# A change to a kernel

A Trainium2 kernel in Tile. Each change is traced through the code before it is run; then its result is given, and at the end why.

## The inputs

From the reference program:

~~~python
kernel_name = 'mk_gnn_preln_d1_gnn_r8_e85c33'
_drawn_inputs = setup_inputs
def setup_inputs(seed: int=0):
    np.random.seed(seed)
    _w = jnp.asarray
    def _rec_inputs():
        import jax
        import jax.numpy as jnp
        _gk = jax.random.key(seed)
        x = -6.415e-05 + 1 * jax.random.normal(jax.random.fold_in(_gk, 1), (1250, 1024), jnp.float32)
        src = jax.random.randint(jax.random.fold_in(_gk, 2), (20000,), 0, 1250, jnp.int32)
        dst = jax.random.randint(jax.random.fold_in(_gk, 3), (20000,), 0, 1250, jnp.int32)
        _o = jnp.argsort(dst, stable=True)
        src = src[_o]
        dst = dst[_o]
        edge_type_8 = jax.random.randint(jax.random.fold_in(_gk, 12), (20000,), 0, 8, jnp.int32)
        return (x, src, dst, edge_type_8)
    x, src, dst, edge_type_8 = _rec_inputs()
    def _L0_gnn_setup():
        import jax, jax.numpy as jnp
        import numpy as np
        N, D, R, E = (1250, 1024, 8, 10000)
        def _rgcn(x, edge_index, edge_type, weight, root, bias):
            src, dst = (edge_index[0], edge_index[1])
            msgs = x[src]
            out = x @ root + bias
            n = x.shape[0]
            for r in range(weight.shape[0]):
                mask = (edge_type == r).astype(x.dtype)
                sums = jax.ops.segment_sum(msgs * mask[:, None], dst, num_segments=n)
                cnt = jax.ops.segment_sum(mask, dst, num_segments=n)
                mean = sums / jnp.maximum(cnt, 1.0)[:, None]
                out = out + mean @ weight[r]
            return out
        key = jax.random.key(seed)
        ks = jax.random.split(key, 8)
        s = 1.0 / np.sqrt(D)
        x = jax.random.normal(ks[0], (N, D), dtype=jnp.float32)
        edge_index = jax.random.randint(ks[1], (2, E), 0, N, dtype=jnp.int64)
        edge_type = jax.random.randint(ks[2], (E,), 0, R, dtype=jnp.int64)
        weight = jax.random.normal(ks[3], (R, D, D), dtype=jnp.float32) * s
        root = jax.random.normal(ks[4], (D, D), dtype=jnp.float32) * s
        bias = jnp.zeros((D,), dtype=jnp.float32)
        w_gate = jax.random.normal(ks[5], (2 * D, D), dtype=jnp.float32) * (1.0 / np.sqrt(2 * D))
        b_gate = jnp.zeros((D,), dtype=jnp.float32)
        return {'x': x, 'edge_index': edge_index, 'edge_type': edge_type, 'weight': weight, 'root': root, 'bias': bias, 'w_gate': w_gate, 'b_gate': b_gate}
    _L0_gnn_all = _L0_gnn_setup()
    _L0_gnn_in = {k: v for k, v in _L0_gnn_all.items() if k in ('weight', 'root', 'bias', 'w_gate', 'b_gate')}
    del _L0_gnn_all
    return {'x': x, 'src': src, 'dst': dst, 'edge_type_8': edge_type_8, 'L0_gnn_weight': _L0_gnn_in['weight'], 'L0_gnn_root': _L0_gnn_in['root'], 'L0_gnn_bias': _L0_gnn_in['bias'], 'L0_gnn_w_gate': _L0_gnn_in['w_gate'], 'L0_gnn_b_gate': _L0_gnn_in['b_gate']}
def setup_inputs(seed=0):
    import zlib
    import numpy as np
    out = dict(_drawn_inputs(seed))
    spreads = {'L0_gnn_bias': (0.0, 0.1), 'L0_gnn_b_gate': (0.0, 0.1)}
    factors = {}
    for name, (base, spread) in spreads.items():
        noise = np.random.default_rng([zlib.crc32(name.encode()), seed]).standard_normal(out[name].shape)
        drawn = base * np.exp(spread * noise) if base else spread * noise
        out[name] = jnp.asarray(drawn.astype(out[name].dtype))
    for name, factor in factors.items():
        out[name] = (out[name] * factor).astype(out[name].dtype)
    return out
~~~

## The kernel

This version passes the check below. Parts that the changes do not touch are left out, as marked.

~~~python
from contextlib import ExitStack
from itertools import zip_longest
import concourse.bass as bass
import concourse.tile as tile
from concourse import mybir
from concourse.masks import make_identity
from concourse._compat import with_exitstack
# ... lines 8 to 13 stand in the diff
EPS = 1e-5
@with_exitstack
def tile_rgcn_highway(
    ctx: ExitStack,
    tc: tile.TileContext,
    x: bass.AP,
    src: bass.AP,
    dst: bass.AP,
    etype: bass.AP,
    weight: bass.AP,
    root: bass.AP,
    bias: bass.AP,
    w_gate: bass.AP,
    b_gate: bass.AP,
    out: bass.AP,
):
    nc = tc.nc
    eng = mybir.EngineType
    ctx.enter_context(tc.manual_schedule(
        engines={eng.PE, eng.DVE, eng.Activation, eng.Pool, eng.SP}))
    P = 128
    N, D = x.shape
    R = weight.shape[0]
    E = src.shape[0]
    KC = D // P
    KQ = KC // 2
    Q = D // 2
    H = Q // 2
    ND = -(-N // P)
    NP = ND // 2
    NCH = -(-E // P)
    EL = E - (NCH - 1) * P
    G = 2
    R0 = (0, 5, R)
    K = ((28, 14, 13, 12, 11, 10, 9, 8, 7, 6), (20, 10, 8, 7, 7, 6, 5, 5, 4, 3))
    EARLY = 3
    SLOTS = max(max(k) for k in K)
    MORE = 4
    KEYS = ND * P
    NHI = G * ND
    FAR = 1 << 20
    CG = 4
    AT = 4
    GOT = 5
    UB = 4
    LATE = 4
    IDLE = 12
    A11, A12, A22, S1, S2, S3, S4 = range(7)
    A21 = S3
    no_wait = mybir.DependencyQuery.ANY_SYNC
    def nrows(d):
        return min(P, N - d * P)
    def block(d):
        return slice(d * P, d * P + nrows(d))
    def nedges(c):
        return P if c < NCH - 1 else EL
    const = ctx.enter_context(tc.tile_pool(name="const", bufs=1))
    keep = ctx.enter_context(tc.tile_pool(name="keep", bufs=1))
    wpool = ctx.enter_context(tc.tile_pool(name="wpool", bufs=1))
    rows = ctx.enter_context(tc.tile_pool(name="rows", bufs=4))
    dram = ctx.enter_context(tc.tile_pool(name="dram", bufs=1, space=bass.MemoryType.DRAM))
    psum = ctx.enter_context(tc.tile_pool(name="psum", bufs=1, space=bass.MemoryType.PSUM))
    h_dram = dram.tile([N, D], F32, name="h_dram")
    u_dram = [dram.tile([N, D], F32, name=f"u_dram{g}") for g in range(G - 1)]
    hr_dram = dram.tile([N, D], F32, name="hr_dram")
    z_dram = dram.tile([N, D], F32, name="z_dram")
    xh_dram = dram.tile([N, D], F32, name="xh_dram")
    last_dram = dram.tile([N, D], F32, name="last_dram")
    keys_dram = dram.tile([NCH * P], I32, name="keys_dram")
    los_dram = dram.tile([NCH * P], I32, name="los_dram")
    y = [dram.tile([(R0[g + 1] - R0[g]) * N, D], F32, name=f"y{g}") for g in range(G)]
    table = dram.tile([G * KEYS * SLOTS, 1], I32, name="table")
    table_more = dram.tile([G * KEYS * MORE, 1], I32, name="table_more")
    edges_dram = dram.tile([3, P, NCH], F32, name="edges_dram")
    val_dram = dram.tile([G, KEYS], F32, name="val_dram")
    node_dram = [dram.tile([KEYS, 1], I32, name=f"node_dram{g}") for g in range(G)]
    def bank():
        return psum.tile([P, 512], F32, name="ps", bufs=4)
    def lead():
        return psum.tile([P, 512], F32, name="ps_b", bufs=2)
    wbuf = [wpool.tile([P, KQ, Q], F32, name=f"w{i}") for i in range(9)]
    class Factors:
        def __init__(self, w, old=None):
            self.w, self.old = w, old
        def load(self, i, j, to, queue=None, k=slice(0, KQ)):
# ... lines 99 to 103 left out
        def load_first(self, k=slice(0, KQ)):
# ... lines 105 to 116 left out
            self.of = {A11: p["b11"], A12: p["b21"], S4: p["b22"], S1: p["t1"], S2: p["t2"],
                       S3: p["t3"], A22: p["t4"]}
# ... lines 119 to 137 left out
    class Second:
        def __init__(self, f, i):
# ... lines 140 to 149 left out
            self.a11, self.a12, self.a21, self.a22 = [
                h_op[i + o][:, A12, k:k + 2] for o in (0, 1) for k in (0, 2)]
# ... lines 152 to 155 left out
        def left(self):
            nc.vector.tensor_add(self.s1, self.a21, self.a22)
            nc.vector.tensor_sub(self.s2, self.s1, self.a11)
# ... lines 159 to 165 left out
        def first(self):
            self.b, self.c = [bank()[:, :H] for _ in range(2)]
            self.add(self.b, self.a11, self.b11, True)
            nc.scalar.copy(self.p1_p6[:, :H], self.b)
            self.add(self.c, self.s1, self.t1, True)
            nc.scalar.copy(self.p5, self.c)
        def sixth(self):
            self.add(self.b, self.s2, self.t2)
            nc.scalar.copy(self.p1_p6[:, H:], self.b)
            self.add(self.c, self.s4, self.b22)
        def seventh(self):
            self.add(self.b, self.s3, self.t3)
            nc.scalar.copy(self.p7, self.b)
# ... lines 179 to 193 left out
    class Third:
        def __init__(self, f, i, room):
# ... lines 196 to 198 left out
            self.a11, self.a12, self.a21, self.a22 = [
                h_op[i + o][:, S4, k:k + 2] for o in (0, 1) for k in (0, 2)]
# ... lines 201 to 204 left out
            nc.vector.tensor_sub(self.s2, self.s1, self.a11)
            nc.vector.tensor_sub(self.t2, self.b22, self.t1)
        def next_sums(self):
            nc.vector.tensor_sub(self.s1, self.a11, self.a21)
            nc.vector.tensor_sub(self.t1, self.b22, self.b12)
            nc.vector.tensor_sub(self.s2, self.a12, self.s2)
            nc.vector.tensor_sub(self.t2, self.b21, self.t2)
        def hold(self):
            self.c0 = psum.tile([P, CG, P], F32, name="ps_n", bufs=1).rearrange("p c k -> p (c k)")
            return self.c0
        def second(self, c):
            Second.add(self, c[:, :H], self.a12, self.b21)
        def first(self, p):
            self.b = psum.tile([P, CG, P], F32, name="ps_q", bufs=1).rearrange(
                "p c k -> p (c k)")[:, :H]
            self.c = bank()[:, :H]
            self.p = p
            Second.add(self, self.b, self.a11, self.b11, True)
            nc.scalar.copy(self.p[:, :H], self.b)
            Second.add(self, self.c, self.s1, self.t1, True)
            Second.add(self, self.b, self.s2, self.t2)
            nc.scalar.copy(self.p[:, H:], self.b)
        def last(self, c):
            Second.add(self, self.b, self.s1, self.t1)
            Second.add(self, self.c0[:, H:], self.s2, self.b22)
            Second.add(self, c[:, :H], self.a22, self.t2)
        def first_to(self, to):
            nc.vector.tensor_add(to, to, self.p)
            nc.vector.tensor_add(to[:, H:], to[:, H:], self.c)
        def fifth_to(self, to):
            nc.vector.tensor_add(to[:, H:], to[:, H:], self.c)
        def last_to(self, to, to1, c):
            nc.vector.tensor_add(to, to, self.c0)
            nc.vector.tensor_add(to1, to1, c)
            nc.vector.tensor_add(to1.rearrange("p (a n) -> p a n", a=2),
                                 to1.rearrange("p (a n) -> p a n", a=2),
                                 self.b[:, None, :].to_broadcast([P, 2, H]))
    class First:
        def __init__(self, f, i, room, p5):
            b = f.place["b11"]
            self.b11, self.b12, self.b21, self.b22 = [
                b[:, k:k + 2, c:c + H] for k in (0, 2) for c in (0, H)]
            self.a11, self.a12, self.a21, self.a22 = [
                h_op[i + o][:, A11, k:k + 2] for o in (0, 1) for k in (0, 2)]
            self.t1, self.t2, self.s1, self.s2 = room
            self.p5 = p5
        def sums(self):
            Third.sums(self)
        def next_sums(self):
            Third.next_sums(self)
        def early(self):
            self.to0 = lead()
            self.x, y = bank()[:, :H], bank()[:, :H]
            Second.add(self, self.x, self.a11, self.b11, True)
            nc.scalar.copy(self.to0[:, :H], self.x)
            Second.add(self, y, self.s1, self.t1, True)
            nc.scalar.copy(self.p5, y)
            Second.add(self, self.to0[:, :H], self.a12, self.b21)
            Second.add(self, self.x, self.s2, self.t2)
            nc.vector.tensor_add(self.to0[:, H:], self.x, self.p5)
        def late(self):
            self.to1 = lead()
            Second.add(self, self.x, self.s1, self.t1)
            nc.scalar.copy(self.to1.rearrange("p (a n) -> p a n", a=2),
                           self.x[:, None, :].to_broadcast([P, 2, H]))
            Second.add(self, self.to0[:, H:], self.s2, self.b22)
            Second.add(self, self.to1[:, :H], self.a22, self.t2)
            return self.to0
        def fifth_to(self):
            nc.vector.tensor_add(self.to1[:, H:], self.to1[:, H:], self.p5)
    def transposed(aop, part, of, n, relu=False):
        for half, to in enumerate(((A11, A12), (A21, A22))[part]):
            p = bank().rearrange("p (k f) -> p k f", k=KQ)
            for i in range(KQ):
                k = KQ * half + i
                nc.tensor.transpose(p[:, i, :n], of[:n, k * P:(k + 1) * P], ident[:n, :n])
            to_n, p_n = aop[:, to, :, :n], p[:, :, :n]
            if half and relu:
                nc.vector.tensor_scalar_max(to_n, p_n, 0.0)
            elif half:
# ... lines 285 to 290 stand in the diff
        for k in parts:
            to, add, a, b = ((S1, True, A21, A22), (S2, False, S1, A11), (S4, False, A12, S2),
                             (S3, False, A11, A21))[k]
            (nc.vector.tensor_add if add else nc.vector.tensor_sub)(aop[:, to], aop[:, a],
                                                                     aop[:, b])
    def product(aop, w, to, between=lambda j: None, last=None, pieces=1, whole=True,
                fill=None, second=None, third=None, inner=None, first=None, early=None, own=(),
                aside=None, head=False, lone=False):
        c11, c12 = to[0][:, :Q], to[0][:, Q:]
        c21, c22 = to[1][:, :Q], to[1][:, Q:]
        step = [0]
        def add(b, i, fresh=False, at=slice(0, Q), ks=range(KQ)):
            for k in ks:
                nc.tensor.matmul(b[:, at], aop[:, i, k, :], w.of[i][:, k, at],
                                 start=(fresh and k == 0), stop=(k == KQ - 1),
                                 skip_group_check=True)
        def done():
            between(step[0])
            step[0] += 1
        def filled(name):
            if fill and name in fill and fill[name]():
                done()
        def p3():
            add(c, S4)
            if third:
                third(c)
            else:
                nc.vector.tensor_add(c12, c12, c)
            done()
            filled("third")
        def p7():
            d = c21 if third is None else aside()
            add(b, S3)
            nc.scalar.copy(d, b)
            nc.vector.tensor_add(c22, c if lone else c22, d)
            done()
            filled("seventh")
            return d
        def held(name):
            if name not in own:
                return bank()
            return psum.tile([P, CG, P], F32, name=name, bufs=1).rearrange("p c k -> p (c k)")
        def p2(a=None):
            if a is None:
                a = held("ps_q")
                add(a, A12, True)
            else:
                add(a, A12, ks=range(KQ // 2, KQ))
            nc.vector.tensor_add(c11, c11, a)
            done()
        def p1():
            if first is None:
                b = lead()
                add(b, A11, True)
            else:
                b = first.late() if head else first.to1
            nc.scalar.copy(c11, b)
            done()
            filled("first")
            return b
        def p5(c=None):
            if c is None:
                c = inner.hold() if inner and inner.holds else held("ps_n")
                add(c, S1, True)
            else:
                add(c, S1, ks=range(KQ // 2, KQ))
            if not lone:
                nc.scalar.copy(c22, c)
            done()
            filled("fifth")
            return c
        if first and head and early is None and "first" not in fill:
            c = inner.hold() if inner else bank()
            add(c, S1, True, ks=range(KQ // 2))
            b = p1()
            p5(c)
        elif first and head:
            c = p5()
            b = p1()
        else:
# ... lines 371 to 376 left out
        nc.scalar.copy(c12, b)
        done()
        filled("sixth")
        if lone:
            a = held("ps_q")
            add(a, A12, True, ks=range(KQ // 2))
            p7()
            p2(a)
        elif whole and not third:
# ... lines 386 to 389 left out
        else:
# ... lines 391 to 401 left out
            elif not early and not head:
# ... lines 403 to 405 left out
        if lone:
            add(b, A22)
            nc.scalar.copy(c21, b)
            done()
            p3()
        elif pieces == 1:
            add(b, A22)
            if last:
                last(b, 0)
            else:
                nc.scalar.copy(c21, b)
        else:
            for j in reversed(range(pieces)):
                at = slice(j * Q // pieces, (j + 1) * Q // pieces)
                b = bank()
                add(b, A22, True, at)
# ... lines 422 to 445 left out
    def step(s, i, between=lambda j: None, second=None):
        two = paired(s, i)
        if (s, i) == (NM - 2, NP - 1):
            t = [h_op[k][:, S2:S3 + 1].rearrange("p a k f -> p (a k f)") for k in (2, 3)]
# ... lines 450 to 466 left out
        def beside(j):
# ... lines 468 to 473 left out
            if two and i % 2 == 0 and j == 3:
                waiting_first[s, i].fifth_to()
                if i == 0:
                    waiting[0][0].left()
# ... lines 478 to 486 left out
            if two and (i, j) == (1, 6):
                Second(fac[s], 2).left()
# ... lines 489 to 493 left out
            if i == NP - 1:
                if j == 0:
                    new.load_b22()
                elif j == 1:
                    new.make_t1()
                elif j == 3:
                    new.load_b21()
                elif j == 4:
                    new.make_t2()
                elif j == 5 and not coming:
                    new.make_t3()
                elif j == 6 and coming:
# ... lines 506 to 522 left out
        if two:
# ... lines 524 to 539 left out
            elif i == 1:
# ... lines 541 to 551 left out
            elif i == 2 and q:
# ... lines 553 to 556 left out
            elif i == 2:
# ... lines 558 to 561 left out
            elif q:
# ... lines 563 to 571 left out
        product(h_op[i], fac[s], t, between=beside, whole=not two, fill=fill, second=second,
# ... lines 573 to 575 left out
        for part in range(2):
# ... lines 577 to 596 left out
    h_op = [keep.tile([P, 7, KQ, P], F32, name=f"h_op{i}") for i in range(NP)]
    def rows_of(to, of, at, op=OP.bypass):
        nc.gpsimd.indirect_dma_start(
            out=to, out_offset=None, in_=of,
            in_offset=bass.IndirectOffsetOnAxis(ap=at, axis=0), compute_op=op)
    def to_rows(of, frm, at, group):
        nc.gpsimd.memset(apart, 0.0)
        ins = nc.gpsimd.indirect_dma_start(
            out=of, out_offset=bass.IndirectOffsetOnAxis(ap=at, axis=0), in_=frm, in_offset=None)
        tc.declare_no_dep(ins.ins, query=no_wait, group=group, reason="rows differ")
        tc.add_to_no_dep_group(group, ins.ins)
    def slot_rows(g, of, to):
        for d in range(ND):
            rows_of(to[:, d, :], of, node_key[:, g, d:d + 1])
# ... lines 611 to 654 left out
    room = [keep.tile([P, 2, n], F32, name=f"inner{k}") for k, n in enumerate((H, H, P, P))]
    p5_room = keep.tile([P, H], F32, name="inner4")
    with ExitStack() as early:
# ... lines 658 to 660 left out
        def load_x(i, part, t=None, pieces=1):
# ... lines 662 to 669 left out
        def scratch(i, part):
            return h_op[i][:, 2 * part:2 * part + 2].rearrange("p a k f -> p (a k f)")
# ... lines 672 to 722 left out
        def factored(i, blocks):
            for part in range(2):
                transposed(h_op[i], part, blocks[part].ht, blocks[part].n)
# ... lines 726 to 735 left out
        x2 = [load_x(2, 0, h_op[2][:, S1:S2 + 1].rearrange("p a k f -> p (a k f)")), load_x(2, 1)]
# ... lines 737 to 741 left out
        for name, of, pad in (("dst", dst, G * KEYS), ("typ", etype, R), ("src", src, 0)):
            t = ix0.tile([P, 2, P], I32, name=f"e_{name}")
            nc.gpsimd.memset(t[:, 1, :], pad)
            nc.sync.dma_start(t[:, 0, :], of[:P * P].rearrange("(c p) -> c p", p=P))
            nc.sync.dma_start(t[:C2 - 1, 1, :],
                              of[P * P:(NCH - 1) * P].rearrange("(c p) -> c p", p=P))
            nc.sync.dma_start(t[C2 - 1:C2, 1, :EL], of[None, (NCH - 1) * P:])
# ... lines 749 to 758 left out
        transposed(h_op[0], 0, b0[0].ht, b0[0].n, True)
# ... lines 760 to 762 left out
        def second_block():
            transposed(h_op[0], 1, b0[1].ht, b0[1].n)
            fac[0].make_t1(slice(0, 2))
            left(h_op[0], (0,))
            fac[0].make_t1(slice(2, KQ))
            left(h_op[0], (1,))
            fac[0].make_t2(slice(0, 2))
            fac[0].make_t2(slice(2, KQ))
            left(h_op[0], (2, 3))
# ... lines 772 to 786 left out
        before = ix1.tile([P, P], F32, name="before")
# ... lines 788 to 791 left out
        def columns():
# ... lines 793 to 810 left out
            for to, of in ((keys_dram, key_i), (los_dram, lo_i)):
                nc.sync.dma_start(to[:P * P].rearrange("(c p) -> c p", p=P), of[:, 0, :])
                nc.sync.dma_start(to[P * P:].rearrange("(c p) -> c p", p=P), of[:C2, 1, :])
# ... lines 814 to 825 left out
            for of, to in ((key, key_col), (row, row_col)):
                p = bank()
                nc.tensor.transpose(p[:, :P], of[:, 0, :], ident)
                nc.tensor.transpose(p[:, P:P + C2], of[:C2, 1, :], ident[:C2, :C2])
# ... lines 830 to 848 left out
        def slots(ix):
# ... lines 850 to 889 left out
            def load_keys(j):
                c0, m = j * CG, len(chunks(j))
                for name, of, bufs in (("k_bc", keys_dram, 5), ("l_bc", los_dram, 3)):
                    t = now.setdefault(j, {})[name] = ix.tile([P, CG, P], I32, name=name,
                                                              bufs=bufs)
                    nc.sync.dma_start(t[:, :m, :].rearrange("p c e -> p (c e)"),
                                      of[None, c0 * P:(c0 + m) * P].to_broadcast([P, m * P]))
# ... lines 897 to 900 left out
            def as_bf16(j):
                s_b = now[j]["s_b"] = ix.tile([P, CG, 2, NHI], BF16, name="s_b", bufs=3)
                for to, k, n in parts_seen(j):
                    if n:
                        nc.scalar.copy(s_b[:, to:to + n, 0], seen[:, k:k + n])
# ... lines 906 to 932 left out
            def place(j):
                cs, o = chunks(j), now.pop(j)
# ... lines 935 to 937 left out
                for i, c in enumerate(cs):
# ... lines 939 to 964 left out
            for j in range(ng + 3):
                for f, of in ((one_hots, j), (load_keys, j + 1), (as_bf16, j - 2),
# ... lines 967 to 971 left out
                    elif 0 <= of < ng:
                        f(of)
# ... lines 974 to 1005 left out
        def norms():
# ... lines 1007 to 1015 left out
            left(h_op[1])
# ... lines 1017 to 1033 left out
            left(h_op[2])
# ... lines 1035 to 1044 left out
            left(h_op[3])
# ... lines 1046 to 1050 left out
            for part in range(2):
# ... lines 1052 to 1061 left out
                transposed(h_op[4], part, b.ht, b.n)
                b.with_x()
                yield
            left(h_op[4])
            first_part.close()
        def index():
# ... lines 1068 to 1071 left out
            for k, t in enumerate((key_col, row_col.bitcast(F32), rank)):
# ... lines 1073 to 1084 left out
    with ExitStack() as edges_part:
# ... lines 1086 to 1090 left out
        def got():
            t = gpool.tile([P, D], F32, name="got")
            if fresh[0]:
                nc.gpsimd.memset(t, 0.0)
                fresh[0] -= 1
            return t
        def weights(g):
            t_w = got()[:, :ND * SLOTS].rearrange("p (d k) -> p d k", k=SLOTS)
            yield from slot_weights(g, idx[:, g], w_of[:, g], t_w, drc)
        def counts(g):
            t = got()
# ... lines 1102 to 1107 left out
        def add_slot(u, g, d, k, at, w):
            n = nrows(d)
            t = got()
# ... lines 1111 to 1116 left out
        us = {}
# ... lines 1118 to 1127 left out
        def edges(g, blocks, to, late=0, more={}):
# ... lines 1129 to 1131 left out
            reads = [max(-1, starts[b] - (9 if d in more else 5),
                         leaves[b - UB] if b >= UB else -1) for b, d in enumerate(blocks)]
            u, then = {}, {}
            for t in range(-1, leaves[-1] + 4):
                for b, d in enumerate(blocks):
# ... lines 1137 to 1139 left out
                for b, d in enumerate(blocks):
# ... lines 1141 to 1144 left out
                for b, d in enumerate(blocks):
# ... lines 1146 to 1167 left out
        def passes_needed():
            far_k = got()[:, :NHI]
# ... lines 1170 to 1186 left out
        def largest(of, to):
            p = bank()
            nc.tensor.transpose(p[:1, :P], of, ident)
# ... lines 1190 to 1221 left out
        class Passes:
            def __init__(self):
                scratch, edges_of = got(), got()
# ... lines 1225 to 1230 left out
                for k, t in enumerate((self.key_col, row_col, self.done)):
# ... lines 1232 to 1295 left out
                                skip_runtime_bounds_check_because="no more passes than edges")
        with tc.If(passes > 0):
            def further(g, d, ks, at, w):
                n = nrows(d)
                u = upool.tile([P, D], F32, name="u")
                rows_of(u[:n], u_dram[-1][:, :], node[:n, g, d:d + 1])
                for k in ks:
                    add_slot(u, g, d, k, at, w)
                nc.gpsimd.indirect_dma_start(
                    out=u_dram[-1][:, :],
                    out_offset=bass.IndirectOffsetOnAxis(ap=node[:n, g, d:d + 1], axis=0),
                    in_=u[:n], in_offset=None)
            for g in range(G):
                for d in range(ND):
                    if K[g][d] < SLOTS:
                        further(g, d, range(K[g][d], SLOTS), idx[:, g], w_of[:, g])
            p = Passes()
            with tc.For_i(0, passes, 1):
                p.to_table()
                for g in range(G):
                    slot_rows(g, more_rows, p.at)
                    for _ in slot_weights(g, p.at, p.w, p.t, drc):
                        pass
                    for d in range(ND):
                        further(g, d, range(MORE), p.at, p.w)
                p.next()
        LG = G - 1
        HELD = 4
        def to_last(d, u):
            n = nrows(d)
            nc.sync.dma_start(last_dram[d * P:d * P + n, :], u[:n])
        def add_hr(d, u):
            n = nrows(d)
            t = got()
            rows_of(t[:n], hr_dram[:, :], node[:n, LG, d:d + 1])
            us[d] = u
            return lambda: nc.vector.tensor_add(u[:n], u[:n], t[:n])
        def place_of(what, i, part):
            o = ("z", "d").index(what)
            if i % 2:
                w = fac[NM - 1].spare[o].rearrange("p k n -> p (k n)")
                return w[:, part * D:(part + 1) * D]
            return h_op[2 + o][:, 2 * part:2 * part + 2].rearrange("p a k f -> p (a k f)")
        def pair(i):
            return [(part, 2 * i + part, nrows(2 * i + part)) for part in range(2)]
        hs, xhs, adds, outs = {}, {}, [], []
        def scatter_outs():
            while outs:
                d, t = outs.pop(0)
                n = nrows(d)
                to_rows(out, t[:n], node[:n, LG, d:d + 1], "out")
        PIECES = ((2, Q), (4, H), (4, 0))
        piece_at = small.tile([P, len(PIECES)], I32, name="piece_at")
        for k, (m, o) in enumerate(PIECES):
            nc.vector.tensor_scalar(piece_at[:, k:k + 1], node[:, LG, ND - 1:], float(m),
                                    float(o * m // D), op0=OP.mult, op1=OP.add)
        def scatter_piece(o, t):
            m = dict((o, m) for m, o in PIECES)[o]
            k = PIECES.index((m, o))
            n = nrows(ND - 1)
            to_rows(out.rearrange("n (m c) -> (n m) c", m=m), t[:n, o:o + D // m],
                    piece_at[:n, k:k + 1], "out")
        def gate_bias(i):
            for part, d, n in pair(i):
                nc.sync.dma_start(place_of("z", i, part)[:n],
                                  b_gate[None, :].to_broadcast([n, D]))
        def gate_rows(i, j):
            if j == 2 and i + 1 < NP:
                gate_bias(i + 1)
            if j == 0:
                for part, d, n in pair(i):
                    xhs[part] = got()
                    rows_of(xhs[part][:n], xh_dram[:, :], node[:n, LG, d:d + 1])
            if j == (0 if i else 3):
                for part, d, n in pair(i):
                    rows_of(place_of("z", i, part)[:n], z_dram[:, :], node[:n, LG, d:d + 1],
                            OP.add)
            elif j == (2 if i else 5):
                for part, d, n in pair(i):
                    zt, dt = place_of("z", i, part), place_of("d", i, part)
# ... lines 1376 to 1394 stand in the diff
                    u = new_u(d)
                    nc.sync.dma_start(u[:n], last_dram[d * P:d * P + n, :])
                    adds.append(add_hr(d, u))
            elif j == 2:
                while adds:
                    adds.pop(0)()
        def with_hr(d):
            return 0 < d < HELD
        def first_hr(d, u):
            n = nrows(d)
            rows_of(u[:n], hr_dram[:, :], node[:n, LG, d:d + 1], OP.add)
        def keep_u(d, u):
            us[d] = u
        blocks = [*range(HELD, ND), *range(HELD)]
        last = edges(LG, blocks, lambda d, u: (keep_u if with_hr(d) else add_hr if d < HELD
                                               else to_last)(d, u), LATE,
                     {d: first_hr for d in blocks if with_hr(d)})
        next(last)
        between = spread(last, LATE + sum(K[LG]) + GOT + 4, 7 * ((NM - 2 - s) * NP + NP - i))
        while s < NM - 1:
            def beside_h(j):
                between(j)
                if (s, i, j) == (NM - 2, NP - 1, 4):
                    gate_bias(0)
                if (s, i) == (NM - 2, NP - 1):
                    gate_u(0, j)
            step(s, i, beside_h)
            s, i = next(steps, (NM, 0))
        for i in range(NP):
            t = [rows.tile([P, D], F32, name="row") for _ in range(2)]
            def finish(part, of, c0, more=None):
                d = 2 * i + part
                n = nrows(d)
                at = slice(c0, c0 + of.shape[-1])
                to = t[part][:n, at]
                if more is None:
                    nc.vector.tensor_mul(to, of[:n], place_of("d", i, part)[:n, at])
                    nc.vector.tensor_add(to, to, place_of("z", i, part)[:n, at])
                else:
                    nc.vector.tensor_mul(more[:n], of[:n], place_of("d", i, part)[:n, at])
                    nc.vector.tensor_add(to, to, more[:n])
            def beside_u(j):
                if i == 0 and j == 0:
                    fac[NM - 1].make_t4()
                gate_rows(i, j)
                if j == 1:
                    scatter_outs()
                if i + 2 < NP:
                    gate_load(i + 2, j)
                if j == (3 if i else 5):
                    finish(0, t[0][:, Q:], Q)
                if j == (4 if i else 5):
                    finish(1, t[1][:, Q:], Q)
                if j == 5:
                    finish(0, t[0][:, :Q], 0)
                    outs.append((2 * i, t[0]))
                if i + 1 < NP:
                    gate_u(i + 1, j)
            def beside_last(j):
                gate_rows(i, j)
                if j == 1:
                    scatter_outs()
                elif j == 3:
                    finish(0, t[0][:, :Q], 0)
                    finish(0, t[0][:, Q:], Q)
                elif j == 4:
                    finish(1, t[1][:, Q:], Q)
                    scatter_piece(Q, t[1])
                elif j == 5:
                    outs.append((2 * i, t[0]))
                    scatter_outs()
            def finish_last(of, c0, more=None):
                finish(1, of, c0, more)
                if more is not None:
                    scatter_piece(c0, t[1])
            if i < NP - 1:
                product(h_op[i % 2], fac[NM - 1], t, between=beside_u,
                        own=("ps_n", "ps_q"),
                        last=lambda *of: finish(1, *of))
                outs.append((2 * i + 1, t[1]))
            else:
                product(h_op[i % 2], fac[NM - 1], t, between=beside_last, last=finish_last,
                        own=("ps_n", "ps_q"),
                        pieces=2, second=lambda: None,
                        aside=lambda: got()[:, :Q],
                        third=lambda c: finish(0, c, Q, got()[:, :Q]))
# ... lines 1481 to 1498 left out
~~~

## The check

Each version is built for the chip and then run in the instruction-level simulator with its race detector on. The run must end, and the outputs must be finite and agree with the reference within bounds. A version can fail by a data race, a semaphore race, a deadlock, NaN or inf, wrong values, a read of memory that it has not written, or a refusal by the build. The simulator fills memory that was never written with NaN and refuses most reads of bytes that still belong to an earlier tile. Tile gives a tile its slot at its first write; tiles of one tag take their slots in the order in which the code first writes them, while other ready work may be reordered; a deadlock over slots is found when the kernel is built.

## Change 1, to the kernel above

~~~diff
--- before.py
+++ after.py
@@ -8,6 +8,7 @@
 F32 = mybir.dt.float32
 BF16 = mybir.dt.bfloat16
 I32 = mybir.dt.int32
+U16 = mybir.dt.uint16
 AF = mybir.ActivationFunctionType
 OP = mybir.AluOpType
 AX = mybir.AxisListType
@@ -285,6 +286,19 @@
                 nc.vector.tensor_copy(to_n, p_n)
             else:
                 nc.scalar.activation(to_n, p_n, AF.Relu if relu else AF.Copy)
+            if n < P:
+                nc.gpsimd.memset(aop[:, to, :, n:], 0.0)
+    def in_halves(of, n, to):
+        nc.scalar.copy(to.bitcast(U16)[:n].rearrange("p (h c) -> p h c", h=2),
+                       of.bitcast(U16)[:n].rearrange("p (c h) -> p h c", h=2))
+    def turned(of, to):
+        nc.sync.dma_start_transpose(to.bitcast(U16).rearrange("p (c r) -> p c r", r=P),
+                                    of.bitcast(U16))
+    def whole_again(aop, part, of, n):
+        of = of.bitcast(U16).rearrange("p (h a k r) -> p h a k r", h=2, a=2, r=P)
+        for a, to in enumerate(((A11, A12), (A21, A22))[part]):
+            nc.scalar.copy(aop[:, to].bitcast(U16).rearrange("p k (r h) -> p h k r", h=2)[..., :n],
+                           of[:, :, a, :, :n])
             if n < P:
                 nc.gpsimd.memset(aop[:, to, :, n:], 0.0)
     def left(aop, parts=range(4)):
@@ -1376,19 +1390,31 @@
                     nc.vector.tensor_mul(zt[:n], zt[:n], dt[:n])
                     nc.vector.tensor_add(zt[:n], zt[:n], xhs[part][:n])
         def gate_u(i, j):
-            if j == 2:
+            if j < 2 and i:
+                part, d, n = pair(i)[j]
+                nc.scalar.activation(place_of("d", i, part)[:n], us[d][:n], AF.Tanh)
+                halves = got()
+                in_halves(us[d], n, halves)
+                turned(halves, us[d])
+            elif j == 2:
                 for part, d, n in pair(i):
                     hs[part] = got()
                     rows_of(hs[part][:n], h_dram[:, :], node[:n, LG, d:d + 1])
-                    nc.scalar.activation(place_of("d", i, part)[:n], us[d][:n], AF.Tanh)
-            elif j == 3:
+                    if not i:
+                        nc.scalar.activation(place_of("d", i, part)[:n], us[d][:n], AF.Tanh)
+            elif j == 3 and not i:
                 for part, d, n in pair(i):
                     transposed(h_op[i % 2], part, us.pop(d), n)
                 left(h_op[i % 2])
-            elif j == 4:
+            elif i and j in (3, 4):
+                part, d, n = pair(i)[j - 3]
+                whole_again(h_op[i % 2], part, us.pop(d), n)
+            if j == 4:
                 for part, d, n in pair(i):
                     dt = place_of("d", i, part)
                     nc.vector.tensor_sub(dt[:n], dt[:n], hs[part][:n])
+                if i:
+                    left(h_op[i % 2])
         def gate_load(i, j):
             if j == 0:
                 for part, d, n in pair(i):
~~~

### Trace

1. Inventory, in diff order.
- Hunk 1 adds the dtype name `U16`.
- Hunk 2 leaves `transposed` as it was (its `n < P` memset reappears) and adds `in_halves` (ACT copy), `turned` (a DMA transpose from SP) and `whole_again` (ACT copies plus a Pool memset).
- Hunk 3 rewrites `gate_u`. For `i >= 1`, pair members are handled at j = 0 and 1 with a tanh, one `got()` tile, a split and a DMA transpose back into `us[d]`. At j = 3 and 4 `whole_again` fills `h_op[i % 2]`, and `left` moves to j = 4. For `i == 0` the PE path remains.

2. Does the element map hold? D = 1024, so a row is 2048 u16. `in_halves` puts half h of column c at h*1024 + c. `turned` views the target as [128, 16, 128], so block index is h*8 + column/128. `whole_again` splits 2048 as h=2, a=2, k=4, r=128, and h*8 + a*4 + k is the same block. The destination `aop[:, to].bitcast(U16)` is [P, 4, 256], seen as r=128, h=2, so both halves of each fp32 return to their word. The map is right.

3. Does a u16 survive ACT? ScalarE computes in fp32, and every value up to 65535 is exact there. The split is on integers, so NaN patterns do not arise. Both operands are SBUF, so the PSUM rule for narrow writes does not enter.

4. Is the DMA transpose legal? The Trainium skill's DMA page asks for HWDGE issue, an SBUF destination, a 2-byte dtype, a partition count that is a multiple of 16 and 32-byte alignment. It is issued from `nc.sync`, 2-byte, into the tile `us[d]`, with 128 partitions. That explains why `turned` takes no `n`: it passes all of `of` and all of `to`. The same page warns that two transposing streams corrupt each other; the printed new transposes are all on SP, one stream. Whether left-out lines transpose on another queue is not visible.

5. Slots of "got", reached from `beside_u`. For i = 0:
- j = 0: `gate_rows(0, 0)` takes 2 (`xhs`), `gate_load(2, 0)` takes 2 through `add_hr` (d = 4, 5), and `gate_u(1, 0)` takes 1 for `halves`. That is five live, and `GOT = 5`.
- j = 1: one more `halves`; the first has its last reader, the SP transpose, already issued, so its slot can come free.
- j = 2: the two `adds` are consumed before `gate_u(1, 2)` takes two `hs`. Live: 2 + 2, plus possibly a finishing `halves`.
Could `hs[1]` be forced to wait for `xhs[0]`, which is read at j = 5 only? With strict rotation over 5, the version before the change would already give its sixth tile (`hs[1]`) the slot of `xhs[0]`, with `hs[1]` read at j = 4. That version builds, so slots go by release, and the count of five suffices. The pool's own line is left out. No cycle appears for i = 1 either: xhs 2, add 2, halves 1.

6. Are early writes safe? The tanh for pair 1 now lands in `fac[NM - 1].spare[1]` at j = 0 and 1 instead of j = 2. `make_t4()` is called first in the same `beside_u(0)`. Which buffer the spare is, is set in left-out lines. For pair 2 the place is `h_op[3]`, whose previous occupant d of pair 0 was last read by `finish` in product 0, traced before. For `us[2]` and `us[3]`, `keep_u` stored them; `us[4]` and up had their `add_hr` done at j = 2 of the product before the one that reads them. Overwriting `us[d]` by the transpose follows the tanh and the split that read it, a hazard Tile tracks on the same tile.

7. `h_op[i % 2]` for the next pair: at product 0 the target is `h_op[1]`, while the product reads `h_op[0]`. `left` needs A21 and A22 of both parts; member 0 is put back at j = 3 and member 1 at j = 4, and `left` follows in the second `if j == 4`. S3 = A21 is overwritten last, as in `left`'s order. Closed.

8. Now partial rows. `nrows(d)` is 128 for d = 0..8, and for d = 9 it is 1250 - 1152 = 98. First trip: `gate_u(1, 0)`, d = 2, n = 128: `in_halves` writes `to...[:n]`, all 128 partitions, and `turned` reads 128. A middle trip, d = 5, is the same. Last trip: product 3 calls `gate_u(4, 1)`, `pair(4)[1]` = (1, 9, 98). `halves = got()` is a new tile; `in_halves(us[9], 98, halves)` writes partitions 0..97. `turned(halves, us[9])` reads `of.bitcast(U16)`, partitions 0..127.

9. Does anything write partitions 98..127 of that tile? `got()` memsets only while `fresh[0]` is non-zero, counting down once per call. Its initial value is left out, but dozens of `got()` calls precede this one (`add_slot` alone calls it for each slot of each block), so only a count of hundreds would cover it; the evident use is one memset per slot of the pool. The last occupant was another tile such as `xhs`, `hs` or an earlier `halves`. So 30 partitions of 4 KiB are read while they hold an earlier tile's bytes.

10. Does discarding help? `whole_again` keeps only `:n` of r, so the 30 stale columns would never reach `h_op`, and the rest is zeroed by the memset. Numerically the output would be right. The check, however, refuses the read itself, and the DMA names all 128 partitions. The previous path, `of[:n, ...]` with `ident[:n, :n]`, never touched those rows.

11. Weighing. Layout, dtype, slots and order hold in the printed lines. The one fault met on every schedule is the transpose of block 9, reading rows 98..127 of a recycled `got()` tile with no write of its own. The forecast is a refused read of another tile's leftover data. The remaining doubt is whether the hidden initial `fresh` count or the tracking of that read lets it through.

Verdict before the run: it reads memory that it has not written, or goes out of bounds (chance of passing: 21 in 100).

### Result

The version read memory that it had not written, or went out of bounds.

~~~text
RuntimeError: Attempt to read data for sbuf tensor got_11356 (id: 1462) accessed memory that's potentially conflicting with
  - got_11268 (line 1106, id: 1455)
~~~

## Trying a fix

Steps 8 and 9 found this. The refused read of got_11356 fits the `halves` of block 9: `in_halves` fills 98 partitions and `turned` reads 128, so 30 still hold got_11268. The tile needs a full write first; trimming the read to 112, a multiple of 16, still leaves 14.

~~~diff
--- before.py
+++ after.py
@@ -1395,4 +1395,6 @@
                 nc.scalar.activation(place_of("d", i, part)[:n], us[d][:n], AF.Tanh)
                 halves = got()
+                if n < P:
+                    nc.gpsimd.memset(halves, 0.0)
                 in_halves(us[d], n, halves)
                 turned(halves, us[d])
~~~

For block 9 alone, the memset writes all 128 partitions before `in_halves` overwrites 98, and Tile orders memset, copy and transpose on the one tile. The zeros become columns that `whole_again` leaves out. No tile is added, and the memset waits only for an earlier `got()` tile whose readers come before it. A second fault after this transpose, hidden by the stop, is the main risk, with the left-out lines of `product`; neither weighs much. Chance of passing: 84 in 100.

The patched version passed the check.

The run confirms that block 9's transpose no longer reads unwritten rows, and that order and slots held in the simulator; the patched version was not run on a chip. Every row read is now written in the same tile, so the refusal is gone. The memset serves only the check: the surplus columns are dropped with or without it, so the values that reach `h_op` are the same. All of the change stays. The price is one Pool memset over 128 rows, where rows 96 to 127 would do. The same memset could stand inside `in_halves`, ahead of its copy.

## Why change 1 failed

The deciding rule comes from the stated check: most reads of bytes that still belong to an earlier tile are refused, this DMA transpose's among them, whatever later code does with them. Before the change `transposed` read `of[:n, ...]` with `ident[:n, :n]`, so no row past `n` was read. By the code a chip would get the same result without the memset (not run), because the surplus columns are dropped.

The trace in hindsight. The forecast was right, and by the real cause: step 8 set the rows written against the rows read, and step 10 separated the harmless value from the refused read. Step 7 is false where it says "`left` needs A21 and A22 of both parts": `((A11, A12), (A21, A22))[part]` makes A21 and A22 from part 1 alone, and `left` also reads A11 and A12 from part 0. Its conclusion stands, because `left` follows both calls at j = 4. Step 9 guessed at the left-out start of `fresh[0]`; the refused read, and the pass once the patched version writes those rows, bear the guess out. Step 5 rested on the left-out pool line; the program was built and the patched version ran to its end, so its slot doubt is closed.

To carry over. When a row-limited PE transpose is replaced by a whole-tile DMA transpose through a recycled staging tile, compare the rows written with the rows the DMA reads for the last, partial block, even if later code discards the surplus.
